# A change to a kernel

A Trainium2 kernel in raw Bass. Each change is traced through the code before it is run; then its result is given, and at the end why.

## The inputs

From the reference program:

~~~python
kernel_name = 'mk_vit_tower_cls_d2_tok_img2048_r4_7a0588'
~~~

The reference program's inputs, by name, type and shape:

~~~text
x: float32 [16, 128, 64, 2]
cls_tok: float32 [1, 1, 512]
L0_tok_log_dt: float32 [128, 2]
L0_tok_Lambda: float32 [64, 2]
L0_attn_W_in: float32 [512, 64]
L0_attn_W_fwd: float32 [64, 128]
L0_attn_W_bwd: float32 [64, 128]
L0_attn_W_out: float32 [128, 512]
L0_attn_gamma: float32 [512]
L0_attn_beta: float32 [512]
L0_ffn_gate_w: float32 [8, 512]
L0_ffn_w_gate: float32 [8, 256, 512]
L0_ffn_w_up: float32 [8, 256, 512]
L0_ffn_w_down: float32 [8, 512, 256]
L0_ffn_sh_gate: float32 [512, 512]
L0_ffn_sh_up: float32 [512, 512]
L0_ffn_sh_down: float32 [512, 512]
L0_ffn_se_gate_w: float32 [1, 512]
L1_attn_Wq: float32 [32, 512]
L1_attn_Wk: float32 [32, 512]
L1_attn_Wog: float32 [512, 512]
L1_attn_Wig: float32 [512, 512]
L1_attn_g_weight: float32 [512]
L1_ffn_gate_w: float32 [8, 512]
L1_ffn_w_gate: float32 [8, 512, 352]
L1_ffn_w_up: float32 [8, 512, 352]
L1_ffn_w_down: float32 [8, 352, 512]
L1_ffn_sw_gate: float32 [512, 1408]
L1_ffn_sw_up: float32 [512, 1408]
L1_ffn_sw_down: float32 [1408, 512]
L1_ffn_shared_gate_w: float32 [512, 1]
~~~

## The kernel

This version passes the check below. Parts that the changes do not touch are left out, as marked.

~~~python
from contextlib import ExitStack
import concourse.bass as bass
import numpy as np
from concourse import mybir
F32 = mybir.dt.float32
F32R = mybir.dt.float32r
I32 = mybir.dt.int32
U32 = mybir.dt.uint32
ALU = mybir.AluOpType
ACT = mybir.ActivationFunctionType
AX = mybir.AxisListType
P = 128
NB = 16
# ... lines 14 to 16 left out
D = 512
KD = D // P
T = NB + 1
NCOL = NB * NH
NTOK = NB * (NH + 1)
SEQ = NH + 1
NQ = 4
QC = 512
LN_EPS = 1e-5
# ... lines 26 to 28 left out
HC = 16
# ... lines 30 to 33 left out
class Chain:
    def __init__(self, eng, sem, base=0):
        self.eng, self.sem, self.base, self.n = eng, sem, base, 0
    def put(self, ins):
        self.n += 1
        ins.then_inc(self.sem, 1)
    def wait(self):
        self.eng.wait_ge(self.sem, self.base + self.n)
    def link(self, ins):
        self.put(ins)
        self.wait()
def looped(eng, n, body):
    body(0)
    if n > 1:
        with eng.Fori(1, n) as i:
            body(i)
# ... lines 50 to 55 left out
class Arena:
    def __init__(self, tensor, at=0, origin=0):
        self.tensor, self.at, self.origin = tensor, at, origin
    def take(self, *shape, rows=P, dt=F32):
        size = int(np.prod(shape))
        flat = self.tensor[0:rows, self.at - self.origin:self.at - self.origin + size]
        self.at += size + size % 2
        assert self.at - self.origin <= self.tensor.shape[1], self.at
        if dt != F32:
            flat = flat.bitcast(dt)
        if len(shape) == 1:
            return flat
        names = [f"d{k}" for k in range(len(shape))]
        return flat.rearrange(f"p ({' '.join(names)}) -> p {' '.join(names)}",
                              **{n: s for n, s in zip(names[1:], shape[1:])})
def tokenizer(nc, sem, sb, ps, d, h0, hb, h_in):
    a = Arena(sb)
    HH, NG = NH // 2, 3
# ... lines 74 to 86 left out
    nr, ni, dr, di, xr, xi, s0, s1, inv = (a.take(HH) for _ in range(9))
# ... lines 88 to 94 left out
    LO, HI = slice(0, NS), slice(NS, P)
# ... lines 96 to 112 left out
    def sync(sp):
        for k, half in enumerate((LO, HI)):
# ... lines 115 to 122 left out
        def spread(to, half, src, frm, k, s):
            cols = slice(2 * HC * (k % 2), 2 * HC * (k % 2) + 2 * HC)
            sp.dma_start(tab[half, to, 2 * HC * k:2 * HC * (k + 1), :], src[frm, cols, :]).then_inc(s, 16)
# ... lines 126 to 137 left out
        def load(half):
            for u in range(2):
                sp.wait_ge(stored[u], 16 * TI * (2 if half == LO else 4))
            for g in range(NQ):
                sp.dma_start(hb[half, 4 * g:4 * g + 4, :], h0[4 * g:4 * g + 4, half, :].rearrange("b p d -> p b d")).then_inc(h_in[g], 16)
# ... lines 143 to 151 left out
    def vector(v):
# ... lines 153 to 168 left out
        c.link(v.scalar_tensor_tensor(out=dt, in0=ep, scalar=1.0, in1=es, op0=ALU.add, op1=ALU.mult))
# ... lines 170 to 175 left out
        c.link(v.scalar_tensor_tensor(out=ktf, in0=kc[:, 1, 0:NK], scalar=pos[:, 0:1], in1=kc[:, 0, 0:NK], op0=ALU.mult, op1=ALU.add))
# ... lines 177 to 181 left out
        c.put(v.tensor_tensor(fb, dim, fa, ALU.subtract))
        c.link(v.tensor_scalar(p1, fa, V1, None, ALU.mult))
        c.link(v.tensor_scalar(t0, p1, MAGIC, None, ALU.add))
        c.link(v.scalar_tensor_tensor(out=t0, in0=t0, scalar=-MAGIC, in1=p1, op0=ALU.add, op1=ALU.subtract))
        c.put(v.tensor_scalar(p1, t0, -1.0, None, ALU.mult))
        c.link(v.tensor_scalar(q, fb, V2, None, ALU.mult))
        c.put(v.scalar_tensor_tensor(out=q, in0=fa, scalar=V3, in1=q, op0=ALU.mult, op1=ALU.add))
        c.link(v.tensor_scalar(t0, fb, V1, None, ALU.mult))
        c.link(v.scalar_tensor_tensor(out=t0, in0=fa, scalar=V2, in1=t0, op0=ALU.mult, op1=ALU.add))
# ... lines 191 to 194 left out
        c.link(v.tensor_tensor(flo, p1, fhi, ALU.subtract))
# ... lines 196 to 198 left out
        c.link(v.tensor_tensor(fhi, fhi, t0, ALU.subtract))
        def args(out, mm, mmk, kk, ph):
            c.link(v.tensor_scalar(out, mmk, ph, MAGIC, ALU.add, ALU.add))
            c.link(v.scalar_tensor_tensor(out=out, in0=out, scalar=-MAGIC, in1=mm, op0=ALU.add, op1=ALU.subtract))
            c.link(v.scalar_tensor_tensor(out=out, in0=out, scalar=-ph, in1=kk, op0=ALU.add, op1=ALU.subtract))
# ... lines 204 to 218 left out
        for n, t in enumerate((re, im)):
            v.wait_ge(sines, n + 2)
            c.put(v.tensor_tensor(t, t, ke, ALU.mult))
        c.wait()
# ... lines 223 to 227 left out
        c.link(v.scalar_tensor_tensor(out=em, in0=es, scalar=-1.0, in1=em, op0=ALU.add, op1=ALU.add))
# ... lines 229 to 237 left out
        c.put(v.scalar_tensor_tensor(out=xr, in0=dr, scalar=lam[:, 0:1], in1=s0, op0=ALU.mult, op1=ALU.subtract))
        c.link(v.scalar_tensor_tensor(out=xi, in0=dr, scalar=lam[:, 1:2], in1=s1, op0=ALU.mult, op1=ALU.add))
        c.put(v.tensor_tensor(s0, xr, xr, ALU.mult))
        c.link(v.tensor_tensor(s1, xi, xi, ALU.mult))
        c.link(v.scalar_tensor_tensor(out=s0, in0=s0, scalar=1e-7, in1=s1, op0=ALU.add, op1=ALU.add))
        c.link(v.reciprocal(inv, s0))
        for out, g, h, w, x, op in ((cr, nr, xr, ni, xi, ALU.add), (ci, ni, xr, nr, xi, ALU.subtract)):
# ... lines 245 to 253 left out
        c.put(v.tensor_tensor(car, ta, tb, ALU.subtract))
        c.link(v.scalar_tensor_tensor(out=ncai, in0=ncai, scalar=-1.0, in1=ncar, op0=ALU.mult, op1=ALU.subtract))
        v.tensor_tensor(ncar, tb, ta, ALU.subtract).then_inc(tabr, 1)
        v.wait_ge(w_in, 64)
        for k in range(NHC):
            u = k % 2
            hh = slice(k * HC, (k + 1) * HC)
# ... lines 261 to 266 left out
            for b in range(2):
                h8 = slice(k * HC + b * H8, k * HC + (b + 1) * H8)
                o8 = slice(b * H8, (b + 1) * H8)
# ... lines 270 to 274 left out
    def gpsimd(g):
        for k in range(NHC):
            u = k % 2
            hh = slice(k * HC, (k + 1) * HC)
# ... lines 279 to 294 left out
    def scalar(s):
        s.wait_ge(ker, 1)
        s.activation(ke, ke, ACT.Exp).then_inc(sines, 1)
        for n, t in enumerate((re, im)):
            s.wait_ge(arg, n + 1)
            s.activation(t, t, ACT.Sin, scale=-TWO_PI).then_inc(sines, 1)
        for n, t in enumerate((sm[4], sm[3])):
            s.wait_ge(arg, n + 3)
            s.activation(t, t, ACT.Sin, scale=-TWO_PI).then_inc(sines, 1)
        def factors(k):
# ... lines 305 to 308 left out
            hh = slice(k * HC, (k + 1) * HC)
# ... lines 310 to 334 left out
def tile_rows(t):
    return NB if isinstance(t, int) and t == T - 1 else P
def over_tiles(eng, body):
    def pair(i):
        for u in range(2):
            body(2 * i + u, u)
    looped(eng, NB // 2, pair)
    body(T - 1, 0)
def each_tile(body):
    for t in range(T):
        body(t, t % 2)
def early(t):
    return isinstance(t, int) and t < 2
class Norm:
    def __init__(self, arena, chain_sem):
        self.stats = arena.take(T, 6)
# ... lines 351 to 356 stand in the diff
        return Chain(v, self.sem, self.count)
    def closed(self, c):
        self.count += c.n
    def take_stats(self, v, x, t):
        r = tile_rows(t)
        v.bn_stats(self.stats[0:r, t, :], x[0:r, t, :]).then_inc(self.sem, 1)
    def clear(self, v):
        c = self.chain(v)
        c.link(v.memset(self.mv, 1.0))
        self.closed(c)
    def solve(self, v, eps=LN_EPS):
        c = self.chain(v)
        c.n += T
        c.wait()
        for t in range(T):
            r = tile_rows(t)
            c.put(v.bn_aggr(self.mv[0:r, t, :], self.stats[0:r, t, :]))
        c.wait()
        self.newton(v, c, self.mv[:, :, 1], 1.0, eps)
        self.closed(c)
    def solve_some(self, v, c, tiles, eps=LN_EPS):
        c.wait()
        for t in tiles:
            r = tile_rows(t)
            c.put(v.bn_aggr(self.mv[0:r, t, :], self.stats[0:r, t, :]))
# ... lines 382 to 387 stand in the diff
        c.link(v.tensor_scalar(b, var, scale, eps, ALU.mult, ALU.add))
        c.link(v.tensor_scalar(y.bitcast(I32), b.bitcast(I32), 1, None, ALU.arith_shift_right))
        c.link(v.tensor_scalar(y.bitcast(I32), y.bitcast(I32), -1.0, float(0x5F3759DF), ALU.mult, ALU.add))
        for _ in range(3):
            c.link(v.tensor_tensor(a, y, y, ALU.mult))
            c.link(v.scalar_tensor_tensor(out=a, in0=a, scalar=-0.5, in1=b, op0=ALU.mult, op1=ALU.mult))
            c.link(v.scalar_tensor_tensor(out=y, in0=a, scalar=1.5, in1=y, op0=ALU.add, op1=ALU.mult))
    def apply(self, v, out, x, t):
        r = tile_rows(t)
        return v.tensor_scalar(out[0:r, t, :], x[0:r, t, :], self.mv[0:r, t, 0:1], self.rstd[0:r, bass.ds(t, 1)],
                               ALU.subtract, ALU.mult)
TURN_BANKS = (0, 1, 6, 7)
def turn_tile(t_eng, ps_bank, xn, t, ident):
    r = tile_rows(t)
    for k in range(KD):
        ins = t_eng.transpose(ps_bank[:, k * r:(k + 1) * r], xn[0:r, t, k * P:(k + 1) * P], ident[0:r, 0:r])
    return ins
def turned_out(s_eng, ps_bank, xnT, t):
# ... lines 406 to 412 stand in the diff
    wd, wg = a.take(P), a.take(P)
    wout, gam, bet = a.take(D), a.take(D), a.take(D)
    zb, db, gb, hs = (a.take(NB, SEQ) for _ in range(4))
    F = (lambda x: x.rearrange("p b s -> p (b s)"))
    zf, df, gf, hf = F(zb), F(db), F(gb), F(hs)
    NC, CW = 6, NTOK // 6
    HALF = P // 2
    y_solved = []
    GROUPS = (range(0, 4), range(4, 10), range(10, T))
    YORDER = [NB] + list(range(NB))
# ... lines 423 to 428 stand in the diff
    zp, zr = sem("scan_z_products"), sem("scan_z_ready")
    op, dr, gr = sem("scan_gate_products"), sem("scan_delta_ready"), sem("scan_gate_ready")
    sc = sem("scan_states")
    outp, yr = sem("scan_out_products"), sem("scan_y_ready")
    hbr, hr, tch = sem("scan_h_plus_beta"), g.h_ready, sem("scan_scaled_y")
    ctr = sem("scan_centred_y")
    def chunks(eng, body):
        looped(eng, NC // 2, lambda i: (body(2 * i, 0), body(2 * i + 1, 1)))
    def sync(sp):
        sp.dma_start(hb[0:NB, NB, :], d["cls"]).then_inc(h_in[NQ], 16)
        sp.dma_start(ident, d["ident"]).then_inc(w_in, 16)
        for k in range(2):
            sp.dma_start(win[:, :, k * HALF:(k + 1) * HALF], d["W_in"].rearrange("(k p) n -> p k n", p=P)).then_inc(w_in, 16)
        sp.wait_ge(wz, 2)
        for k, w in enumerate((d["W_fwd"], d["W_bwd"])):
            s = slice(k * HALF, (k + 1) * HALF)
# ... lines 445 to 447 left out
        sp.dma_start(gam, d["gamma"].partition_broadcast(P)).then_inc(w_fb, 16)
        sp.dma_start(bet, d["beta"].partition_broadcast(P)).then_inc(w_fb, 16)
    def vector(v):
        v.wait_ge(h_in[0], 32)
        norm.clear(v)
        c = norm.chain(v)
        for tiles in GROUPS:
            for t in tiles:
                if t % NQ == 0:
                    v.wait_ge(h_in[t // NQ], 16 if t == NB else 32)
                norm.take_stats(v, hb, t)
                c.n += 1
            norm.solve_some(v, c, tiles)
            for t in tiles:
                norm.apply(v, xn, hb, t).then_inc(xr, 1)
        def gates(c, u):
            v.wait_ge(op, c + 1)
            cols = bass.ds(c * CW, CW)
            v.tensor_tensor(gf[:, cols], ps[:, 6 + u, 0:CW], zf[:, cols], ALU.mult).then_inc(gr, 1)
        chunks(v, gates)
        v.wait_ge(dr, NC)
        v.memset(db[0:HALF, :, 0], 0.0).then_inc(sc, 1)
        v.memset(db[HALF:P, :, SEQ - 1], 0.0).then_inc(sc, 1)
# ... lines 471 to 474 left out
        v.wait_ge(xr, T)
        v.wait_ge(w_fb, 16 * 7)
        stats_at, aggr_at = {}, {}
        def y_stats(n):
            r = tile_rows(n)
            v.wait_ge(outp, YORDER.index(n) + 1)
            c.put(v.bn_stats(norm.stats[0:r, n, :], ps[0:r, y_bank(n), :]))
            stats_at[n] = c.base + c.n
        def y_mean(n):
            r = tile_rows(n)
            v.wait_ge(norm.sem, stats_at[n])
            c.put(v.bn_aggr(norm.mv[0:r, n, :], norm.stats[0:r, n, :]))
            aggr_at[n] = c.base + c.n
        def y_gamma(n):
            r = tile_rows(n)
# ... lines 490 to 495 stand in the diff
            if 1 <= i <= T:
# ... lines 497 to 528 stand in the diff
        p.memset(wg, 0.0).then_inc(wz, 1)
        p.wait_ge(w_fb, 16 * 7)
        p.wait_ge(xr, T)
        for n in YORDER:
            r = tile_rows(n)
            p.tensor_tensor(hb[0:r, n, :], hb[0:r, n, :], bet[0:r], ALU.add).then_inc(hbr, 1)
        p.wait_ge(hbr, T)
        for k, n in enumerate(lent):
            r = tile_rows(n)
            p.wait_ge(ctr, k + 1)
            p.tensor_tensor(hb[0:r, n, :], yb[0:r, n, :], hb[0:r, n, :], ALU.add).then_inc(tch, 1)
    def scalar(s):
        for n in range(T):
            s.wait_ge(turned, n + 1)
            turned_out(s, ps[:, TURN_BANKS[n % 4], :], xnT, n).then_inc(tev, 1)
        for q in range(NQ):
            s.wait_ge(zp, q + 1)
            s.activation(zb[:, 4 * q:4 * q + 4, 1:SEQ], ps[:, 2 + q, :].rearrange("p (b n) -> p b n", b=4), ACT.Copy).then_inc(zr, 1)
        s.wait_ge(zp, NQ + 1)
        s.activation(zb[:, :, 0], ps[:, 6, 0:NB], ACT.Copy).then_inc(zr, 1)
        def deltas(c, u):
# ... lines 550 to 558 stand in the diff
        def project(cols, w, bank):
            for k in range(KD):
                mm = t.matmul(ps[:, bank, 0:w], win[:, k, :], xnT[:, k, cols], start=(k == 0), stop=(k == KD - 1))
            mm.then_inc(zp, 1)
        for n in range(T):
            t.wait_ge(xr, n + 1)
            if n >= 4:
                t.wait_ge(tev, n - 3)
            turn_tile(t, ps[:, TURN_BANKS[n % 4], :], xn, n, ident).then_inc(turned, 1)
            if n == 7:
                project(slice(0, QC), QC, 2)
        t.wait_ge(tev, T)
        for q in range(1, NQ):
            project(slice(q * QC, (q + 1) * QC), QC, 2 + q)
        project(slice(NCOL, NTOK), NB, 6)
        t.wait_ge(zr, NQ + 1)
        t.wait_ge(w_fb, 16 * 7)
        def gates(c, u):
            if not early(c):
                t.wait_ge(dr, c - 1)
                t.wait_ge(gr, c - 1)
            cols = bass.ds(c * CW, CW)
            t.matmul(ps[:, 4 + u, 0:CW], wd, zf[:, cols], start=True, stop=True)
            t.matmul(ps[:, 6 + u, 0:CW], wg, zf[:, cols], start=True, stop=True).then_inc(op, 1)
        chunks(t, gates)
        t.wait_ge(sc, 4)
        for i, n in enumerate(YORDER):
            if i >= 8:
                t.wait_ge(yr, i - 7)
            r = tile_rows(n)
            y = ps[0:r, y_bank(n), :]
            t.matmul(y, hs[:, :, 0] if n == NB else hs[:, n, 1:SEQ], wout, start=True, stop=False)
            t.matmul(y, ident[0:r, 0:r], xn[0:r, n, :], start=False, stop=True).then_inc(outp, 1)
    def done(sp):
        sp.wait_ge(hr, KEPT)
# ... lines 594 to 599 stand in the diff
SF = P
NU = NQ + 1
# ... lines 602 to 608 stand in the diff
    FR = [min(P, F - P * f) for f in range(NF)]
    GW, DW = KD * 2 * F, NF * D
    EW = GW + DW
    SGW = KD * 2 * SF
    ex = g.experts[:, 0:NE * EW].rearrange("p (e w) -> p e w", e=NE)
    exg, exd = (lambda e, k, j, w: ex[:, e, k * 2 * F + j:k * 2 * F + j + w]), (lambda e, f, r: ex[0:r, e, GW + f * D:GW + (f + 1) * D])
    r = Arena(g.rounded, g.y_at, g.y_at)
    xnL = r.take(KD, NTOK)
    wrh, wrl = r.take(KD, NE + 1), r.take(KD, NE + 1)
    r.at = g.scratch_at - KD * NTOK
    xnT = r.take(KD, NTOK)
    whl = r.take(2, 2, SGW + D)
    hid, hidc = r.take(2, 2, QC), r.take(2, RC)
    assert r.at == g.high_at
    w = Arena(g.high, g.high_at, g.high_at)
    wraw = w.take(SGW + D)
    scT = g.high[0:NE + 1, w.at - g.high_at:w.at - g.high_at + NTOK]
    sil, silc = w.take(2, QC), w.take(RC)
    b = Arena(g.high, max(g.xn_at + NE * EW, g.high_at), g.high_at)
    xgT, esil, ehid, ehT = b.take(2, KD, P), b.take(2, F), b.take(2, F), b.take(2, NF, P)
    a = Arena(g.high, max(b.at, w.at - 2 * QC - RC + NTOK), g.high_at)
    ey = a.take(2, D)
    xg = a.take(2, D)
    lg, oh0, oh1, t8, mm8 = (a.take(T, NE) for _ in range(5))
    sg, m1, m2, wt = a.take(T), a.take(T), a.take(T), a.take(2, T)
    cnt, base, incl, one8 = (a.take(NE) for _ in range(4))
# ... lines 635 to 637 left out
    cmp = Arena(g.high, w.at, g.high_at).take(NTILE * NE).rearrange("p (t e) -> p t e", e=NE)
    etab = a.take(NTILE)
    eti = a.take(NTILE, dt=I32)
    a.at = max(a.at, g.high_at + GLA_HIGH)
# ... lines 642 to 644 left out
    xd, slots, hd = dram["xn"], dram["slots"], dram["h"]
# ... lines 646 to 664 left out
    def load_block(sp, name2, dst_g, dst_d, b, s):
        sp.dma_start(dst_g, d[name2 + "_gate_up"][b].rearrange("p k f -> p (k f)")).then_inc(s, 16)
        full = NF if FR[-1] == P else NF - 1
        sp.dma_start(dst_d(slice(0, P), 0, full), d[name2 + "_down"][b, 0:full * P, :].rearrange("(f p) n -> p f n", p=P)).then_inc(s, 16)
        if full < NF:
            sp.dma_start(dst_d(slice(0, FR[-1]), full, NF), d[name2 + "_down"][b, full * P:F, :].unsqueeze(1)).then_inc(s, 16)
    def load_expert(sp, e, s):
        load_block(sp, name, ex[:, e, 0:GW], lambda r, f0, f1: ex[r, e, GW + f0 * D:GW + f1 * D].rearrange("p (f n) -> p f n", n=D), e, s)
    def sync(sp):
# ... lines 674 to 676 left out
        for dst, src in ((valid, d["valid"]), (tri, d["before"]), (ones, d["ones"])):
# ... lines 678 to 682 left out
        before(sp)
        shared(0)
        sp.dma_start(slots, d["spare_slots"].bitcast(U32)).then_inc(zs, 16)
        sp.wait_ge(xr, T)
        sp.dma_start(xd_rows[1:SEQ], xn[:, 0:NB, :]).then_inc(xs, 16)
        sp.dma_start(xd_rows[0], xn[0:NB, NB, :]).then_inc(xs, 16)
# ... lines 689 to 691 left out
        sp.dma_start(xd[SPARE:, :], xn[:, 0, :]).then_inc(xs, 16)
        sp.dma_start(hd[SPARE:, :], xn[:, 0, :]).then_inc(xs, 16)
# ... lines 694 to 706 left out
        with sp.Fori(3, NSH) as b:
# ... lines 708 to 710 left out
        for q in range(NQ):
            sp.wait_ge(acc, (NSH - 1) * T + max(unit_rank(t) for t in range(4 * q, 4 * q + 4)) + 1)
            sp.dma_start(hd_rows[1:SEQ, 4 * q:4 * q + 4], hb[:, 4 * q:4 * q + 4, :]).then_inc(hst, 16)
        sp.wait_ge(acc, NSH * T)
        sp.dma_start(hd_rows[0], hb[0:NB, NB, :]).then_inc(hst, 16)
        sp.wait_ge(dn, NSH * T)
# ... lines 717 to 724 left out
    def blocks(eng, body):
        pairs = (NSH - 2) // 2
# ... lines 727 to 730 left out
        for b in range(2 * pairs + 1, NSH):
# ... lines 732 to 736 left out
    def score_bank(q):
        return 4 + q if q < NQ else 2
    def unit_cols(m):
        if m == 0:
            return slice(NTOK - RC, NTOK)
        return slice((m - 1) * QC, min(m * QC, NTOK - RC))
    def unit_tiles(m, late=None):
        tiles = list(range(4 * (m - 1), min(4 * m, NB - 1))) + ([NB - 1, NB] if m == 1 else [])
        return tiles if late is None else tiles[2:] if late else tiles[:2]
# ... lines 746 to 760 left out
    def is_last(b):
        return isinstance(b, int) and b == NSH - 1
    def vector(v):
        if made is None:
            norm.solve(v)
        def lo(t, u):
            v.wait_ge(tev, t + 1)
            r = tile_rows(t)
            src = ps[:, u, 0:KD * r].rearrange("p (k n) -> p k n", k=KD)
            cols = slice(NCOL, NTOK) if r == NB else bass.ds(t * P, P)
            v.tensor_tensor(xnL[:, :, cols], src, xnT[:, :, cols], ALU.subtract).then_inc(xl, 1)
        def ready(t):
            if made is None:
                norm.apply(v, xn, hb, t).then_inc(xr, 1)
        for t in range(3):
            ready(t)
        def quarter(q):
            for j in range(4):
                ready(4 * q + j + 3)
                lo(4 * q + j, j)
                if made is not None:
                    made[0](4 * q + j)
            if is_first(q):
                v.wait_ge(r_in, 7 * 16)
                v.wait_ge(wrr, 1)
                v.tensor_tensor(wrl, wr, wrh, ALU.subtract).then_inc(wrr, 1)
        if made is None:
            looped(v, NQ - 1, quarter)
        else:
            for q in range(NQ - 1):
                quarter(q)
# ... lines 792 to 796 left out
        def split(b, u):
            v.wait_ge(whr, b + 1)
            v.tensor_tensor(whl[:, u, 1], wraw, whl[:, u, 0], ALU.subtract).then_inc(wlr, 1)
        split(0, 0)
        c = norm.chain(v)
# ... lines 802 to 807 left out
        c.wait()
# ... lines 809 to 819 left out
        c.link(v.tensor_tensor(wt[:, 0, :], m1, m2, ALU.subtract))
        v.tensor_tensor(wt[:, 1, :], m2, m1, ALU.subtract).then_inc(rt, 1)
        for oh in (oh0, oh1):
            c.put(v.tensor_tensor(oh, oh, wide(valid), ALU.mult))
        c.wait()
# ... lines 825 to 828 left out
        def segments():
# ... lines 830 to 835 left out
            c.link(v.tensor_tensor(upto, upto, in_tile, ALU.subtract))
# ... lines 837 to 840 left out
        def slots_of():
            c.link(v.tensor_tensor(base, incl, cnt, ALU.subtract))
            c.link(v.tensor_scalar(base, base, float(P), None, ALU.mult))
            v.wait_ge(rt, RANKED)
            c.link(v.tensor_tensor(mm8, mm8, bc(base.unsqueeze(1), 1, T), ALU.add))
            for j, oh in enumerate((oh0, oh1)):
# ... lines 847 to 853 left out
        def tile_experts():
# ... lines 855 to 857 left out
            norm.closed(c)
        ROUTING = {("mul", 1): segments, ("lo", 1): slots_of, ("early", 1): tile_experts}
        def block(b, u):
            for what, m in DVE_STEPS:
                if what == "mul":
                    v.wait_ge(silr, b * NU + m + 1)
                    v.tensor_tensor(unit_sil(m), unit_sil(m), unit_banks(m)[1], ALU.mult).then_inc(mulr, 1)
                elif what == "lo":
                    v.wait_ge(hir, b * NU + m + 1)
                    v.tensor_tensor(unit_hid(m, 1), unit_sil(m), unit_hid(m, 0), ALU.subtract).then_inc(hidr, 1)
                elif what == "split":
                    if not is_last(b):
                        split(b + 1, 1 - u)
                elif m < NU - 1:
                    adds(b, m, unit_tiles(m, what == "late"))
                elif not is_first(b):
                    adds(b - 1, m, unit_tiles(m, what == "late"))
                if is_first(b) and (what, m) in ROUTING:
                    ROUTING[what, m]()
        def adds(b, m, tiles):
            for t in tiles:
                rows, r = tile_rows(t), unit_rank(t)
# ... lines 880 to 882 left out
                v.scalar_tensor_tensor(out=hb[0:rows, t, :], in0=ps[0:rows, 4 + r % 3, :], scalar=sg[0:rows, t:t + 1],
                                       in1=hb[0:rows, t, :], op0=ALU.mult, op1=ALU.add).then_inc(acc, 1)
        blocks(v, block)
        adds(NSH - 1, NU - 1, unit_tiles(NU - 1))
# ... lines 887 to 914 left out
    def e_up(u):
        return ps[:, u, F:2 * F] if 2 * F <= QC else ps[:, 2 * u + 1, 0:F]
    def e_gate(u):
        return ps[:, u, 0:F] if 2 * F <= QC else ps[:, 2 * u, 0:F]
    def tiles_1_on(eng, body):
# ... lines 920 to 922 left out
        looped(eng, NTILE // 2 - 1, pair)
    def gpsimd(p):
# ... lines 925 to 927 left out
        def scatter(t, u):
            r = tile_rows(t)
# ... lines 930 to 936 left out
        for t in range(NTILE + LAG):
# ... lines 938 to 942 left out
            if t >= LAG:
                o = t - LAG
                p.wait_ge(eyr, o + 1)
                if o:
                    p.wait_ge(yst[1 - o % 2], 16 * ((o + 1) // 2))
                else:
                    p.wait_ge(hst, 16 * (NQ + 1))
                p.indirect_dma_start(out=hd, out_offset=bass.IndirectOffsetOnAxis(ap=idx_u[:, o, 0:1], axis=0),
                                     in_=ey[:, o % 2], in_offset=None, compute_op=ALU.add).then_inc(yst[o % 2], 16)
    def scalar(s):
        def turn(t, u):
            s.wait_ge(turned, t + 1)
            turned_out(s, ps[:, u, :], xnT, t).then_inc(tev, 1)
        def split(b, u):
            s.wait_ge(w_in, 32 * (b + 1))
# ... lines 958 to 970 stand in the diff
            s.wait_ge(scp, q + 1)
            cols, w = (slice(NCOL, NTOK), NB) if q == NQ else (slice(q * QC, (q + 1) * QC), QC)
            s.activation(scT[:, cols], ps[0:NE + 1, score_bank(q), 0:w], ACT.Copy).then_inc(scr, 1)
        s.wait_ge(rt, DIFFERENCES)
        s.activation(tab[:, :, :, 1].rearrange("p t j -> p j t"), wt, ACT.Sigmoid).then_inc(sgm, 1)
        s.activation(sg, sg, ACT.Sigmoid).then_inc(sgm, 1)
        def block(b, u):
            for what, m in ACT_STEPS:
                if what == "silu":
                    s.wait_ge(gu, b * NU + m + 1)
                    if not (is_first(b) and m < 3):
                        s.wait_ge(hidr, unit_before(b, m))
                    s.activation(unit_sil(m), unit_banks(m)[0], ACT.Silu).then_inc(silr, 1)
                elif what == "hi":
# ... lines 985 to 1003 left out
        rows_turned(1, 1)
        tiles_1_on(s, lambda t, u: (silu(t, u), rows_turned(t + 1, 1 - u)))
        silu(NTILE - 1, 1)
    def tensor(t):
        def split_products(out, lhs, rhs, ks):
            for k in range(ks):
                for i, (x, y) in enumerate(((0, 0), (0, 1), (1, 0))):
                    mm = t.matmul(out, lhs(k, x), rhs(k, y), start=(k == 0 and i == 0),
                                  stop=(k == ks - 1 and i == 2))
            return mm
        xT = (xnT, xnL)
        wrs = (wrh, wrl)
        def scores(q):
# ... lines 1017 to 1023 stand in the diff
            turn_tile(t, ps[:, n % 4, :], xn, n, ident).then_inc(turned, 1)
            if n == 7:
                t.wait_ge(wrr, 2)
            if n % 4 == 3 and n > 4:
                scores((n - 7) // 4)
        t.wait_ge(tev, T)
        t.wait_ge(xl, T)
        for q in range(NQ - 1, NU):
            scores(q)
        for n in range(T):
            r = tile_rows(n)
            t.wait_ge(scr, n // 4 + 1)
            cols = slice(NCOL, NTOK) if r == NB else slice(n * P, (n + 1) * P)
            t.transpose(ps[0:r, 3, 16 * n:16 * n + NE + 1], scT[:, cols], ident[0:NE + 1, 0:NE + 1]).then_inc(rp, 1)
# ... lines 1038 to 1042 left out
        def block(b, u):
# ... lines 1044 to 1047 left out
            for m in range(1, NU):
# ... lines 1049 to 1052 left out
                if m > 1:
                    before = [(b, u, tile) for tile in unit_tiles(m - 1)]
                elif is_first(b):
                    before = []
                else:
                    before = [(b - 1, 1 - u, tile) for tile in unit_tiles(NU - 1)]
                step = 0
                for j in range(2):
                    for k in range(KD):
                        for i, (x, y) in enumerate(PARTS):
# ... lines 1063 to 1068 left out
                            if before and step in (16, 20):
                                down(*before.pop(0))
                for args in before:
# ... lines 1072 to 1074 left out
        def down(b, u, tile):
            rows, r = tile_rows(tile), unit_rank(tile)
# ... lines 1077 to 1088 left out
        for tile in unit_tiles(NU - 1):
            down(NSH - 1, (NSH - 1) % 2, tile)
# ... lines 1091 to 1097 left out
        def gate_up(n, u):
# ... lines 1099 to 1103 left out
            if 2 * F <= QC:
                for k in range(KD):
                    mm = t.matmul(ps[:, u, 0:2 * F], xgT[:, u, k], exg(e, k, 0, 2 * F), start=(k == 0), stop=(k == KD - 1))
            else:
                for j in range(2):
                    for k in range(KD):
                        mm = t.matmul(ps[:, 2 * u + j, 0:F], xgT[:, u, k], exg(e, k, j * F, F), start=(k == 0), stop=(k == KD - 1))
# ... lines 1111 to 1126 left out
        t.wait_ge(acc, NSH * T)
# ... lines 1128 to 1142 left out
def gla_layer(nc, sem, sb, ps, d, hd, h_in, h_got, g, before, stored, xr_next, rest):
    hb, ident, norm = g.h, g.ident, g.norm
    KH, BL, NBL, NG = 32, 32, 4, 4
    ROWS3 = 2 * KH + NB
    xn = Arena(g.low).take(T, D)
    raw = Arena(g.gla_raw, g.y_at, g.y_at)
    wqk, wog, wig = raw.take(KD, 2 * KH), raw.take(KD, D), raw.take(KD, D)
    mask = raw.take(P)
    f = Arena(g.gla_rounded, raw.at, raw.at)
    wo, wi = f.take(2, KD, D), f.take(2, KD, D)
    xT = f.take(2, 2, KD, P)
    atcF, xc3, xwc3, accF = f.take(NB, P), f.take(D), f.take(D), f.take(NG * P)
    a = Arena(sb, f.at)
    kb = a.take(NBL, NG, SEQ)
    qr, sq, kk, av, bv, pv = (a.take(NG, SEQ) for _ in range(6))
    kcz, own, ss, xg16 = a.take(NBL, ROWS3), a.take(NB), a.take(T), a.take(KD, NB)
    assert a.at <= g.high_at
    a = Arena(g.high, g.high_at, g.high_at)
    xg = a.take(2, KD, QC)
    sg, pb, xw, ats, junk, gw = a.take(2, D), a.take(2, D), a.take(2, D), a.take(2, P), a.take(D), a.take(D)
    F = (lambda x: x.rearrange("p b s -> p (b s)"))
    w_in, wsp = sem("gla_weights_loaded"), sem("gla_weights_split")
    xr, turned, tev, xl = sem("gla_xn_ready"), sem("gla_turned"), sem("gla_xnT_ready"), sem("gla_xnT_lo_ready")
# ... lines 1166 to 1172 left out
    hr = sem("gla_h_ready")
    ORDER = [NB] + list(range(NB))
# ... lines 1175 to 1178 left out
    bands = [slice(KH * q, KH * q + KH) for q in range(NG)]
    rows_of = (lambda n: NB if n == NB else P)
    def sync(sp):
        before(sp)
# ... lines 1183 to 1189 left out
        sp.dma_start(hb[0:NB, NB, :], hd_rows[0]).then_inc(h_in[NQ], 16)
        for q in range(NQ):
            sp.dma_start(hb[:, 4 * q:4 * q + 4, :], hd_rows[1:SEQ, 4 * q:4 * q + 4]).then_inc(h_in[q], 16)
    def vector(v):
        c = norm.chain(v)
# ... lines 1195 to 1198 left out
        c.put(v.memset(own, 0.0))
        v.memset(xc3[0:ROWS3].bitcast(F32), 0.0).then_inc(c3, 1)
        v.memset(xwc3[0:ROWS3].bitcast(F32), 0.0).then_inc(c3, 1)
        c.wait()
        for j in range(3):
            c.put(v.tensor_copy(own[KH * j:KH * j + NB], ident[KH * j:KH * j + NB, KH * j:KH * j + NB]))
        for tiles in GROUPS:
            for n in tiles:
                if n % NQ == 0:
                    v.wait_ge(h_in[n // NQ], h_got[n // NQ] + 16)
                norm.take_stats(v, hb, n)
                c.n += 1
            norm.solve_some(v, c, tiles)
            for n in tiles:
                norm.apply(v, xn, hb, n).then_inc(xr, 1)
        v.wait_ge(xr, 1)
        v.wait_ge(c3, 4)
        v.tensor_tensor(xc3[KH:KH + NB], xn[0:NB, NB, :], xc3[0:NB], ALU.subtract).then_inc(c3, 1)
        v.wait_ge(wsp, 2)
        for w, to in ((wog, wo), (wig, wi)):
            v.tensor_tensor(to[:, 1], w, to[:, 0], ALU.subtract).then_inc(wsp, 1)
        def low_part(j):
# ... lines 1221 to 1223 left out
            v.tensor_tensor(xT[:, j % 2, 1, :, 0:r], ps[:, TB2[j % 2], 0:KD * r].rearrange("p (k n) -> p k n", k=KD),
                            xT[:, j % 2, 0, :, 0:r], ALU.subtract).then_inc(xl, 1)
        def cls_xw():
            v.wait_ge(xwr, 1)
            v.wait_ge(c3, 7)
            v.tensor_tensor(xwc3[KH:KH + NB], ps[0:NB, XW_BANK, :], xwc3[0:NB], ALU.subtract).then_inc(c3, 1)
# ... lines 1230 to 1233 left out
        starts = slice(1, SEQ, BL)
# ... lines 1235 to 1237 left out
        c.link(v.tensor_tensor_scan(F(pv), F(av), F(bv), 0.0, ALU.mult, ALU.add))
        low_part(1)
        c.link(v.reciprocal(F(av), F(pv)))
# ... lines 1241 to 1249 left out
        for q, band in enumerate(bands):
            for j in range(3):
                at = KH * j + NG * q
                c.put(v.tensor_copy(kcz[band, :, at:at + NG], kb[band, :, :, 0]))
        c.wait()
# ... lines 1255 to 1266 left out
        def cls_attention():
            v.wait_ge(atcr, 1)
            v.tensor_tensor(accF[2 * KH:ROWS3], ps[2 * KH:ROWS3, ACC_BANK, :], accF[2 * KH:ROWS3], ALU.subtract).then_inc(atcr, 1)
            v.wait_ge(atcr, 2)
            spread = bc(accF[0:ROWS3].rearrange("p (b n) -> p b n", b=NG).unsqueeze(1), 1, NG)
            mine = bc(own[0:ROWS3].rearrange("p (q b) -> p q b", b=NG).unsqueeze(3), 3, P)
# ... lines 1273 to 1282 left out
        def roots(js):
            cols = slice(js[0], js[-1] + 1)
            norm.newton(v, c, ss[:, cols], 1.0 / D, LN_EPS, cols)
        def into_h(j):
# ... lines 1287 to 1289 left out
            v.scalar_tensor_tensor(out=hb[0:r, n, :], in0=xn[0:r, n, :], scalar=norm.rstd[0:r, j:j + 1], in1=hb[0:r, n, :], op0=ALU.mult, op1=ALU.add).then_inc(hr, 1)
            v.wait_ge(hr, j + 1)
            norm.take_stats(v, hb, n)
            c.n += 1
        def solved(js):
            tiles = [ORDER[j] for j in js]
            for some in ([NB], tiles[1:]) if NB in tiles else (tiles,):
                norm.solve_some(v, c, some)
        def next_xn(j):
            norm.apply(v, xn, hb, ORDER[j]).then_inc(xr_next, 1)
        after = {j: [] for j in range(T)}
        for first, last in ((0, 4), (4, 8), (8, 12), (12, 15)):
            js = range(first, last)
            after[last] += [(roots, js), *((into_h, j) for j in js[:2])]
            after[last + 1] += [*((into_h, j) for j in js[2:]), (solved, js)]
            after[min(last + 2, T - 1)] += [(next_xn, j) for j in js]
        masked(0)
        cls_attention()
        for j in range(T):
# ... lines 1309 to 1314 left out
            for what, x in after[j]:
                what(x)
        gated(T - 1)
        js = range(T - 2, T)
        def last(k):
            if k == 1:
                roots(js)
            elif k == 3 or k == 4:
                into_h(js[k - 3])
            elif k == 6:
                solved(js)
            elif k == 7:
                for j in js:
                    next_xn(j)
                norm.closed(c)
        rest.append(last)
    def gpsimd(p):
        p.wait_ge(w_in, 5 * 16)
        for j, n in enumerate(ORDER):
# ... lines 1334 to 1337 left out
            p.tensor_tensor(xn[0:r, n, :], pb[0:r, j % 2], gw[0:r], ALU.mult).then_inc(gwr, 1)
    def scalar(s):
# ... lines 1340 to 1353 left out
        def band_cls():
            s.wait_ge(qk, 1)
            for q, band in enumerate(bands):
                cols = slice(NG * q, NG * q + NG)
                s.activation(qr[band, :, 0], ps[0:KH, CLS_BANK, cols], ACT.Copy).then_inc(bnd, 1)
                s.activation(kk[band, :, 0], ps[KH:2 * KH, CLS_BANK, cols], ACT.Sigmoid).then_inc(bnd, 1)
# ... lines 1360 to 1364 left out
        for i in range(T):
            turn(i)
            if i == 3:
                band_cls()
                for to in (xc3[0:NB], xc3[2 * KH:ROWS3]):
                    if to is not None:
                        s.wait_ge(c3, 2)
                        s.activation(to, xn[0:NB, NB, :], ACT.Copy).then_inc(c3, 1)
# ... lines 1373 to 1378 left out
        s.activation(av, kk, ACT.Sigmoid, scale=-1.0).then_inc(bnd, 1)
# ... lines 1380 to 1417 left out
    def tensor(t):
# ... lines 1419 to 1425 left out
        for i, n in enumerate(ORDER):
            t.wait_ge(xr, i + 1)
            if i >= 3:
                t.wait_ge(tev, i - 2)
            turn_tile(t, ps[:, TB1[i % 3], :], xn, n, ident).then_inc(turned, 1)
# ... lines 1431 to 1436 left out
        def turn(j):
# ... lines 1438 to 1442 left out
            turn_tile(t, ps[:, TB2[j % 2], :], xn, ORDER[j], ident).then_inc(turned, 1)
        def rows_by(j, w, out, stop):
            r = rows_of(ORDER[j])
            for k in range(KD):
                for i, (x, y) in enumerate(PARTS):
# ... lines 1448 to 1484 left out
        def outs(j):
            n = ORDER[j]
            u, r, last = j % 2, rows_of(n), n == NB
# ... lines 1488 to 1493 left out
            mm = t.matmul(ps[0:r, O_BANKS[u], :], ats[0:r, u, 0:r], xn[0:r, n, :], start=True, stop=last)
            if not last:
# ... lines 1496 to 1498 left out
            mm = t.matmul(ps[0:r, G_BANKS[u], :], ats[0:r, u, 0:r], xw[0:r, u], start=False, stop=last)
            if not last:
# ... lines 1501 to 1521 left out
ROUNDED = 2 * KD * NTOK + 448 + 4 * (2 * KD * P + D) + 4 * QC + 2 * RC
GLA_RAW = KD * 64 + 2 * KD * D + P
GLA_ROUNDED = 2 * 2 * KD * D + 4 * KD * P + NB * P + 3 * D
EXPERTS = NE * (KD * 2 * 352 + 3 * D)
GLA_HIGH = 2 * KD * QC + 3 * 2 * D + 2 * P + 2 * D
HELD = T * D + P + 14 * T + 8
WORDS = 51 * 1024 - HELD - HELD % 8
class Shared:
    def __init__(self, nc, sem, held, arena):
        kept = Arena(held)
        self.h = kept.take(T, D)
        self.ident = kept.take(P)
        self.norm = Norm(kept, sem("norm_chain"))
        self.xn_at = arena.at
        self.xn = arena.take(T, D)
        self.y_at = arena.at
        self.y = arena.take(T, D)
        self.xnT = arena.take(KD, NTOK)
        self.scratch_at = arena.at
        self.h_ready = sem("h_after_scan")
        self.high_at = self.y_at + ROUNDED
    def look_through(self, nc, base):
        def over(name, start, end, dt=F32):
            return nc.alloc_sbuf_tensor_at(name, [P, end - start], dt, offset=base + 4 * start)
# ... lines 1546 to 1551 left out
def tower(nc, d, out):
    with ExitStack() as ctx:
        def sem(name):
            return ctx.enter_context(nc.semaphore(name))
        held = ctx.enter_context(nc.sbuf_tensor("held", [P, HELD], F32))
        base = -(-nc.sbuf_base // 32) * 32
        sb = ctx.enter_context(nc.sbuf_tensor("sb", [P, WORDS], F32))
        ps = ctx.enter_context(nc.psum_tensor("ps", [P, 8, 512], F32))
        h0 = nc.dram_tensor("tokens", (NB, NH, D), F32).ap()
        dram = {"xn": nc.dram_tensor("xn_rows", (SPARE + P, D), F32).ap(),
                "slots": nc.dram_tensor("slot_tokens", (NSLOT, 2), U32).ap(),
                "h": nc.dram_tensor("h_rows", (SPARE + P, D), F32).ap()}
        arena = Arena(sb)
# ... lines 1565 to 1577 stand in the diff
        def _(sp):
            tok[0](sp)
            scan[0](sp)
            ffn0[0](sp)
            gla[0](sp)
            ffn1[0](sp)
            ffn1[5](sp)
            rows = out.rearrange("b s d -> (b s) d")
            for q in range(NQ):
                part = slice(q * NTOK // NQ, (q + 1) * NTOK // NQ)
                sp.dma_start(rows[part, :], dram["h"][part, :]).then_inc(h_out, 16)
            sp.wait_ge(h_out, 16 * NQ)
        @block.vector
        def _(v):
            tok[1](v)
            scan[1](v)
            ffn0[1](v)
            gla[1](v)
            ffn1[1](v)
        @block.gpsimd
        def _(p):
            tok[2](p)
            scan[2](p)
            ffn0[2](p)
            gla[2](p)
            ffn1[2](p)
        @block.scalar
        def _(s):
            tok[3](s)
            scan[3](s)
            ffn0[3](s)
            gla[3](s)
            ffn1[3](s)
        @block.tensor
        def _(t):
            tok[4](t)
            scan[4](t)
            ffn0[4](t)
            gla[4](t)
            ffn1[4](t)
def laid_out(i):
# ... lines 1619 to 1628 left out
    def router(gate, shared):
        return np.concatenate([gate.T, shared.reshape(D, 1)], axis=1).reshape(KD, P, -1).transpose(1, 0, 2)
    T01 = (0, 2, 1)
    a = {
# ... lines 1633 to 1644 left out
        "ffn0_sh_down": f["L0_ffn_sh_down"].T.reshape(4, P, D),
# ... lines 1646 to 1652 left out
        "ffn1_sh_down": f["L1_ffn_sw_down"].reshape(11, P, D),
        "iota_tiles": np.arange(NTILE, dtype=np.float32),
        "valid": np.arange(T * P).reshape(T, P).T < NTOK,
        "before": np.triu(np.ones((P, P)), 1),
        "ones": np.ones((P, P)),
        "cls": np.broadcast_to(f["cls_tok"][0], (NB, D)),
# ... lines 1659 to 1669 left out
def kernel(**inputs):
# ... lines 1671 to 1677 left out
    out = nc.dram_tensor("out", (NB, SEQ, D), F32, kind="ExternalOutput").ap()
# ... lines 1679 to 1681 left out
~~~

## The check

Each version is built for the chip and then run in the instruction-level simulator with its race detector on. The run must end, and the outputs must be finite and agree with the reference within bounds. A version can fail by a data race, a semaphore race, a deadlock, NaN or inf, wrong values, a read of memory that it has not written, or a refusal by the build. The simulator fills memory that was never written with NaN and refuses most reads of bytes that still belong to an earlier tile.

## Change 1, to the kernel above

~~~diff
--- before.py
+++ after.py
@@ -351,6 +351,7 @@
         self.mv = arena.take(T, 2)
         self.rstd = arena.take(T)
         self.half = arena.take(T, 2)
+        self.shift = arena.take(T)
         self.sem = chain_sem
         self.count = 0
     def chain(self, v):
@@ -382,6 +383,11 @@
         c.wait()
         cols = slice(tiles[0], tiles[-1] + 1)
         self.newton(v, c, self.mv[:, cols, 1], 1.0, eps, cols)
+    def shifts(self, v, c, cols):
+        c.link(v.scalar_tensor_tensor(out=self.shift[:, cols], in0=self.mv[:, cols, 0], scalar=-1.0, in1=self.rstd[:, cols], op0=ALU.mult, op1=ALU.mult))
+    def scaled(self, s, out, x, t):
+        r = tile_rows(t)
+        return s.activation(out[0:r, t, :], x[0:r, t, :], ACT.Identity, bias=self.shift[0:r, t:t + 1], scale=self.rstd[0:r, t:t + 1])
     NEWTON = 12
     def newton(self, v, c, var, scale, eps, cols=slice(0, T)):
         y, a, b = self.rstd[:, cols], self.half[:, cols, 0], self.half[:, cols, 1]
@@ -406,7 +412,7 @@
     r = tile_rows(t)
     dst = xnT[:, :, NCOL:NTOK] if r == NB else xnT[:, :, bass.ds(t * P, P)]
     return s_eng.activation(dst, ps_bank[:, 0:KD * r].rearrange("p (k n) -> p k n", k=KD), ACT.Copy)
-def scan_layer(nc, sem, sb, ps, d, h_in, g, at):
+def scan_layer(nc, sem, sb, ps, d, h_in, g, at, rest, solved):
     a = Arena(sb, at)
     hb, xn, xnT, yb, ident, norm = g.h, g.xn, g.xnT, g.y, g.ident, g.norm
     win = a.take(KD, P)
@@ -423,6 +429,9 @@
     KEPT = 7
     FREED = T - KEPT
     own, lent = YORDER[FREED:], YORDER[:FREED]
+    OWN, ALL = slice(own[0], own[-1] + 1), slice(0, T)
+    FIRST, REST = slice(0, own[0]), slice(own[0], T)
+    SOLVED_AT = {6: ALL, 11: slice(4, own[0])}
     y_bank = (lambda n: YORDER.index(n) % 8)
     wz, w_in, w_fb = sem("scan_zeroed"), sem("scan_weights_loaded"), sem("scan_block_weights_loaded")
     xr, turned, tev = sem("scan_xn_ready"), sem("scan_turned"), sem("scan_xnT_ready")
@@ -490,6 +499,23 @@
             y = ps[0:r, y_bank(n), :]
             v.wait_ge(norm.sem, aggr_at[n])
             v.scalar_tensor_tensor(out=y if n in own else yb[0:r, n, :], in0=y, scalar=norm.mv[0:r, n, 0:1], in1=gam[0:r], op0=ALU.subtract, op1=ALU.mult).then_inc(yr, 1)
+        def lent_stats(k):
+            v.wait_ge(tch, k + 1)
+            norm.take_stats(v, hb, lent[k])
+            c.n += 1
+        def h_own(k):
+            n = own[k]
+            v.scalar_tensor_tensor(out=hb[:, n, :], in0=ps[:, y_bank(n), :], scalar=norm.rstd[:, n:n + 1], in1=hb[:, n, :], op0=ALU.mult, op1=ALU.add).then_inc(hr, 1)
+        def own_stats(k):
+            v.wait_ge(hr, k + 1)
+            norm.take_stats(v, hb, own[k])
+            c.n += 1
+        def aggregated(tiles):
+            c.wait()
+            for n in tiles:
+                r = tile_rows(n)
+                c.put(v.bn_aggr(norm.mv[0:r, n, :], norm.stats[0:r, n, :]))
+            c.wait()
         for i in range(T + 2):
             if i < T:
                 y_stats(YORDER[i])
@@ -497,32 +523,39 @@
                 y_mean(YORDER[i - 1])
             if i >= 2:
                 y_gamma(YORDER[i - 2])
+            if i in SOLVED_AT:
+                c.wait()
+                norm.newton(v, c, norm.mv[:, SOLVED_AT[i], 1], 1.0, LN_EPS, SOLVED_AT[i])
+                y_solved.append(c.base + c.n)
+            if i >= T - 3:
+                lent_stats(i - T + 3)
+        for k in range(5, FREED):
+            lent_stats(k)
         c.wait()
-        norm.newton(v, c, norm.mv[:, :, 1], 1.0, LN_EPS)
-        norm.closed(c)
-        y_solved.append(norm.count)
+        norm.newton(v, c, norm.mv[:, OWN, 1], 1.0, LN_EPS, OWN)
+        aggregated(lent[1:])
+        norm.newton(v, c, norm.mv[:, FIRST, 1], 1.0, LN_EPS, FIRST)
+        norm.shifts(v, c, FIRST)
+        solved.append(c.base + c.n)
         v.wait_ge(hbr, T)
         v.wait_ge(yr, T)
-        def h_own(k):
-            n = own[k]
-            r = tile_rows(n)
-            v.scalar_tensor_tensor(out=hb[0:r, n, :], in0=ps[0:r, y_bank(n), :], scalar=norm.rstd[0:r, n:n + 1], in1=hb[0:r, n, :], op0=ALU.mult, op1=ALU.add).then_inc(hr, 1)
-        def own_stats(k):
-            v.wait_ge(hr, k + 1)
-            norm.take_stats(v, hb, own[k])
-        def lent_stats(k):
-            v.wait_ge(tch, k + 1)
-            norm.take_stats(v, hb, lent[k])
-        h_own(0)
-        h_own(1)
-        own_stats(0)
-        todo = [(own_stats, k) if h else (h_own, k + 1) for k in range(1, KEPT) for h in range(2) if h or k + 1 < KEPT]
-        for k in range(FREED):
-            lent_stats(k)
-            what, i = todo.pop(0)
-            what(i)
-        for what, i in todo:
-            what(i)
+        def last(k):
+            if 1 <= k <= 3:
+                h_own(2 * k - 2)
+                h_own(2 * k - 1)
+            if k == 4:
+                h_own(KEPT - 1)
+            if 2 <= k <= 4:
+                own_stats(2 * k - 4)
+                own_stats(2 * k - 3)
+            if k == 5:
+                own_stats(KEPT - 1)
+                aggregated([*own, NB])
+                norm.newton(v, c, norm.mv[:, REST, 1], 1.0, LN_EPS, REST)
+                norm.shifts(v, c, REST)
+                solved.append(c.base + c.n)
+                norm.closed(c)
+        rest.append(last)
     def gpsimd(p):
         p.wait_ge(h_in[0], 32)
         p.memset(wd, 0.0).then_inc(wz, 1)
@@ -550,9 +583,10 @@
             s.wait_ge(op, c + 1)
             s.activation(df[:, bass.ds(c * CW, CW)], ps[:, 4 + u, 0:CW], ACT.Sigmoid).then_inc(dr, 1)
         chunks(s, deltas)
-        s.wait_ge(norm.sem, y_solved[0])
-        for n in lent:
+        for k, n in enumerate(lent):
             r = tile_rows(n)
+            s.wait_ge(norm.sem, y_solved[0 if k < 5 else 1])
+            s.wait_ge(yr, k + 1)
             s.activation(yb[0:r, n, :], yb[0:r, n, :], ACT.Copy, scale=norm.rstd[0:r, n:n + 1]).then_inc(ctr, 1)
     def tensor(t):
         t.wait_ge(w_in, 3 * 16)
@@ -594,6 +628,7 @@
         sp.wait_ge(tch, FREED)
     return sync, vector, gpsimd, scalar, tensor, done
 NE = 8
+SOLVED_FIRST = 9
 NTILE = (2 * NTOK + NE * (P - 1)) // P
 NSLOT = NTILE * P
 SPARE = NTOK
@@ -602,7 +637,7 @@
 RC = P + NB
 def by_sequence(rows):
     return rows[0:NTOK, :].rearrange("(b s) d -> s b d", s=SEQ)
-def ffn_layer(nc, sem, sb, ps, d, dram, g, name, F, NSH, before, xr, made):
+def ffn_layer(nc, sem, sb, ps, d, dram, g, name, F, NSH, before, xr, made, solved):
     hb, ident, norm = g.h, g.ident, g.norm
     xn = Arena(g.low).take(T, D)
     NF = -(-F // P)
@@ -958,13 +993,25 @@
             if not (isinstance(b, int) and b < 2):
                 s.wait_ge(dn, b * T - T)
             s.activation(whl[:, u, 0], wraw, ACT.Copy).then_inc(whr, 1)
+        def apply(t):
+            if solved is not None and t < T:
+                s.wait_ge(norm.sem, solved[0 if t < SOLVED_FIRST else 1])
+                norm.scaled(s, xn, hb, t).then_inc(xr, 1)
         def quarter(q):
             for j in range(4):
                 turn(4 * q + j, j)
+                if solved is not None:
+                    apply(4 * q + j + 2)
             if is_first(q):
                 s.wait_ge(r_in, 7 * 16)
                 s.activation(wrh, wr, ACT.Copy).then_inc(wrr, 1)
-        looped(s, NQ, quarter)
+        if solved is None:
+            looped(s, NQ, quarter)
+        else:
+            for t in range(2):
+                apply(t)
+            for q in range(NQ):
+                quarter(q)
         turn(NB, 0)
         split(0, 0)
         for q in range(NU):
@@ -1017,7 +1064,7 @@
             cols, w = (slice(NCOL, NTOK), NB) if q == NQ else (slice(q * QC, (q + 1) * QC), QC)
             split_products(ps[0:NE + 1, score_bank(q), 0:w], lambda k, p: wrs[p][:, k, :], lambda k, p: xT[p][:, k, cols], KD).then_inc(scp, 1)
         for n in range(T):
-            t.wait_ge(xr, min(n + 1 + (made is not None), T))
+            t.wait_ge(xr, min(n + 1 + (solved is None), T))
             if n >= 4:
                 t.wait_ge(tev, n - 3)
                 t.wait_ge(xl, n - 3)
@@ -1565,13 +1612,13 @@
         g = Shared(nc, sem, held, arena)
         g.look_through(nc, base)
         h_in = [sem(f"h_loaded{q}") for q in range(NQ + 1)]
-        gla_rest = []
+        scan_rest, scan_solved, gla_rest = [], [], []
         xn_ready = [sem(f"ffn{k}_xn_ready") for k in range(2)]
         tok = tokenizer(nc, sem, sb, ps, d, h0, g.h, h_in)
-        scan = scan_layer(nc, sem, sb, ps, d, h_in, g, g.scratch_at)
-        ffn0 = ffn_layer(nc, sem, sb, ps, d, dram, g, "ffn0", 256, 4, scan[5], xn_ready[0], None)
+        scan = scan_layer(nc, sem, sb, ps, d, h_in, g, g.scratch_at, scan_rest, scan_solved)
+        ffn0 = ffn_layer(nc, sem, sb, ps, d, dram, g, "ffn0", 256, 4, scan[5], xn_ready[0], scan_rest, scan_solved)
         gla = gla_layer(nc, sem, sb, ps, d, dram["h"], h_in, [32] * NQ + [16], g, lambda sp: sp.wait_ge(ffn0[6], NTILE), ffn0[5], xn_ready[1], gla_rest)
-        ffn1 = ffn_layer(nc, sem, sb, ps, d, dram, g, "ffn1", 352, 11, lambda sp: sp.wait_ge(gla[5], 5), xn_ready[1], gla_rest)
+        ffn1 = ffn_layer(nc, sem, sb, ps, d, dram, g, "ffn1", 352, 11, lambda sp: sp.wait_ge(gla[5], 5), xn_ready[1], gla_rest, None)
         h_out = sem("h_stored")
         block = ctx.enter_context(nc.Block())
         @block.sync
~~~

### Trace

1. Hunks in order.
- `Norm`: new `shift` of T words in `held`.
- `shifts` (VectorE, writes `shift`) and `scaled` (ScalarE `Identity` with bias and scale pointers) are added.
- `scan_layer` gains `rest` and `solved`, plus `OWN`, `FIRST`, `REST`, `SOLVED_AT`.
- `lent_stats`, `h_own` and `own_stats` move up, and `aggregated` is new. Newton for y is split at i=6 and i=11 and for `OWN`. The final adds into `hb` of the seven own tiles move into `last(k)`, appended to `rest`.
- Scan ScalarE: each lent tile waits on `y_solved[0 or 1]` and on `yr`.
- `SOLVED_FIRST = 9`; `ffn_layer` gains `solved`.
- ffn ScalarE: `apply(t)` makes `xn` for ffn0 and increments `xr`.
- ffn TensorE: the lead on `xr` now depends on `solved is None`.
- `tower`: ffn0 gets `scan_rest, scan_solved`; ffn1 gets `gla_rest, None`.

2. Space in `held`. `Norm` takes 102 + 34 + 18 + 34 + 18 = 206 words, odd sizes rounded up. `HELD` allows 14*17 + 8 = 246 beyond `h` and `ident`. It fits.

3. Tracing order of the Python lists. `scan[1](v)` runs before `ffn0[1](v)`, so `made[0]` exists. The scalar block is traced after the vector block, so `y_solved` and `solved` are filled: `y_solved` by i=6 and i=11, `solved[0]` in the scan, `solved[1]` in `last(5)`, called in ffn0's quarter 1. `norm.closed(c)` runs there too, before ffn0's `c = norm.chain(v)`. The counts stay consistent.

4. Tile sets. `YORDER` is 16,0,...,15; `FREED` is 10. So `lent` is 16,0..8 and `own` is 9..15. `FIRST` is 0..8, `REST` 9..16, matching `SOLVED_FIRST = 9`. At i=6 the means of `YORDER[0..5]` (16,0..4) exist, which covers lent k<5 (16,0..3). At i=11 means up to index 10 exist, and `slice(4, 9)` covers lent k=5..9. The first ALL solve also touches unfinished columns, but `mv` was set by `clear` and the first norm, and those columns are solved again.

5. Do the rewrites of `rstd` meet ScalarE's reads? The i=11 solve writes columns 4..8; lent k<5 read 16,0..3. `OWN` is disjoint from lent. The `FIRST` solve follows `lent_stats(k)`, which waits `tch`, itself behind `ctr`. Those reads are finished by then.

6. Does the early `lent_stats(0)` at i=14 deadlock? It needs `tch` 1, hence `ctr` 1, hence `y_solved[0]` and `yr` 1, all issued before by VectorE, and `hbr` T from GpSimd, which needs only `w_fb` and `xr`. No cycle appears.

7. Operands. `scaled` takes [r,1] SBUF bias and scale, which the Trainium skill's ScalarE page allows; the identity is hb*rstd - mean*rstd, as wanted. `shift` is written by `shifts(FIRST)` before `solved[0]` and by `shifts(REST)` before `solved[1]`. Its bytes are written before any read.

8. ffn0 progress. ScalarE does `apply(0)`, `apply(1)`, then `turn(0)`, `apply(2)`, and so on. TensorE's n-th turn needs `xr` n+1, already applied by then. `apply(9)` stands after `turn(7)` and needs `last(5)`, after `lo(5)`, which needs `tev` 6. No cycle among these lines. `before(sp)` waits `hr` 7, reached at `last(4)` in quarter 1, while quarter 0 ends with `r_in` at 112; whether all seven loads stand before `before(sp)` is in left-out lines, so this is left open.

9. Now the moved PSUM read. `y_gamma` leaves an own tile in PSUM: `out=y if n in own`. With `y_bank = YORDER.index(n) % 8`, tile 9 (index 10) is in bank 2, tile 10 in 3, 11 in 4, 12 in 5, 13 in 6, 14 in 7, tile 15 (index 16) in bank 0. `h_own` reads `ps[:, y_bank(n), :]`. Before the change all `h_own` calls preceded ffn0's first `ready`, on the same engine, so ffn0's turns came after. Where are they now? `last(1)` does tiles 9 and 10 after `lo(1)`; `last(2)` tiles 11 and 12; `last(3)` 13 and 14; `last(4)` tile 15 after `lo(4)`.

10. What holds ffn0's TensorE off those banks? Its loop is `t.wait_ge(xr, min(n + 1 + (solved is None), T))`, then for n>=4 `tev` and `xl`, then `turn_tile(t, ps[:, n % 4, :], ...)`. No wait on `hr` is in it. `xr` comes from `apply`, which for t<9 waits only for `solved[0]`, a count reached before any `h_own` is issued.

11. First trips. `apply(0)` passes, `xr`=1, and turn 0 writes bank 0, where tile 15's y still lies. Turn 1 writes bank 1, which is free. After `turn(0)` ScalarE runs `apply(2)`, `xr`=3, and turn 2 writes bank 2, where tile 9's y waits. VectorE meanwhile does `lo(0)`, `last(0)` (nothing), `lo(1)` behind `tev` 2, then `h_own(0)` reading bank 2. `tev` 2 comes from `turn(1)` after `apply(2)`; TensorE's turn 2 and VectorE's `h_own(0)` share no semaphore. Turn 3 into bank 3 against `h_own(1)` is the same. The Trainium skill's PSUM page says two engines on the same bank and quadrant collide and that the hardware does not arbitrate, so only a semaphore could order these.

12. Bank 0, middle trip. `lo(4)` waits `tev` 5, so turns 0 and 4 have both overwritten bank 0 before `h_own(6)` reads it. That read gets transposed `xn` in place of tile 15's y on every schedule, so wrong values follow too. Turn 8 into bank 0 needs `xl` 5, given by `lo(4)` before `h_own(6)`, so it also races with that read. Later, `scores(0)` at n=7 writes `score_bank(0)` = 4, where tile 11 is read by `h_own(2)` in `last(2)`; turn 7 needs `xl` 4, whose `lo(3)` is issued after `last(2)`, and the read is only earlier in issue.

13. Could a left-out line rescue it? The changed hunk and the following context print the whole TensorE loop from its `for` through `turn_tile`, and both layers receive the same `ps`. No printed line remaps the banks.

14. Weighing. The new access at fault is `h_own` reading banks 2, 3 and 0 while ffn0's turns write them. The unordered pair at bank 2 is met first and a race detector reports it; the overwritten tile 15 would give wrong values in the output comparison. The forecast is a data race, with wrong values as the second candidate.

Verdict before the run: it fails with a data race (chance of passing: 5 in 100).

### Result

The version failed with a data race.

~~~text
PsumBankConflict: PSUM bank conflict (core 0): DVE READ(ps) and the earlier PE WRITE(ps) both use PSUM bank 2, partitions 0-31, and nothing orders them: the earlier instruction is PE instruction #274 and engine DVE is only synchronized with PE instructions through #270.
Prior Instruction I-5747 :  PE Matmult out=[dt.float32@ps_set+1408:[[4096, 128], [1, 128]]] in=[dt.float32@held_set+8704:[[9078, 128], [1, 128]], dt.float32@moe_xn_49_set+1408:[[8704, 128], [1, 128]]] start_tensor_calc=True stop_tensor_calc=True is_transpose=True tile_size=(128, 128) tile_position=(0, 0)  update:S[ffn0_turned]++1
Current Instruction I-1135 : DVE TensorScalarPtr out=[dt.float32@held_set+4608:[[9078, 128], [1, 512]]] in=[dt.float32@ps_set+1024:[[4096, 128], [1, 512]], dt.float32@held_set+8977:[[9078, 128], [1, 1]], dt.float32@held_set+4608:[[9078, 128], [1, 512]]] op0=AluOpType.mult reverse0=False op1=AluOpType.add reverse1=False apply_transpose=False is_tensor_scalar_addr=False is_scalar_tensor_tensor=True is_tensor_tensor_scan=False negate_second_output=False  update:S[h_after_scan]++1
~~~

## Trying a fix

Step 11 found it: the message's DVE read at `ps_set+1024` is `h_own(0)` on bank 2; PE #274, counted by `ffn0_turned`, is turn 2, beyond the synchronized #270. Banks 2, 3 and 0 (step 12) must be emptied before `solved[0]` admits the turns.

~~~diff
--- before.py
+++ after.py
@@ -430,4 +430,5 @@
     FREED = T - KEPT
     own, lent = YORDER[FREED:], YORDER[:FREED]
+    own_order = [own[0], own[1], own[-1], *own[2:-1]]
     OWN, ALL = slice(own[0], own[-1] + 1), slice(0, T)
     FIRST, REST = slice(0, own[0]), slice(own[0], T)
@@ -505,9 +506,9 @@
             c.n += 1
         def h_own(k):
-            n = own[k]
+            n = own_order[k]
             v.scalar_tensor_tensor(out=hb[:, n, :], in0=ps[:, y_bank(n), :], scalar=norm.rstd[:, n:n + 1], in1=hb[:, n, :], op0=ALU.mult, op1=ALU.add).then_inc(hr, 1)
         def own_stats(k):
             v.wait_ge(hr, k + 1)
-            norm.take_stats(v, hb, own[k])
+            norm.take_stats(v, hb, own_order[k])
             c.n += 1
         def aggregated(tiles):
@@ -534,16 +535,17 @@
         c.wait()
         norm.newton(v, c, norm.mv[:, OWN, 1], 1.0, LN_EPS, OWN)
+        v.wait_ge(hbr, T)
+        v.wait_ge(yr, T)
+        for k in range(3):
+            h_own(k)
         aggregated(lent[1:])
         norm.newton(v, c, norm.mv[:, FIRST, 1], 1.0, LN_EPS, FIRST)
+        v.wait_ge(hr, 3)
         norm.shifts(v, c, FIRST)
         solved.append(c.base + c.n)
-        v.wait_ge(hbr, T)
-        v.wait_ge(yr, T)
         def last(k):
-            if 1 <= k <= 3:
-                h_own(2 * k - 2)
-                h_own(2 * k - 1)
-            if k == 4:
-                h_own(KEPT - 1)
+            if 1 <= k <= 2:
+                h_own(2 * k + 1)
+                h_own(2 * k + 2)
             if 2 <= k <= 4:
                 own_stats(2 * k - 4)
~~~

Tiles 9, 10 and 15 leave banks 2, 3 and 0 before `shifts` completes `solved[0]`, so every turn follows those reads. Banks 4 to 7 are read in `last(1)` and `last(2)`; `last(3)` waits for `hr` 4 before `wrr` 2 admits `scores(0)`, and later scores follow `last(4)`. Statistics use the same order, and `hr` still reaches 7, now inside quarter 0. A fault in left-out loads or aliases, hidden so far, is the main risk. Chance of passing: 82 in 100.

The patched version passed the check.

The run confirms the order: it passed with tiles 9, 10 and 15 read before `solved[0]`; no chip run was made. The patch cures the fault and gives up the overlap of three `h_own` calls with ffn0's turns. The cause's "must be emptied before `solved[0]`" is too strong: TensorE could wait on `hr` itself, given tile 15's read ahead of turn 0. The new order of tiles in `last(k)` was not tested alone.

## Why change 1 failed

The deciding rule, from the message and the PSUM page, is that two engines on one bank and quadrant need ordering. Before the change, `own_stats` waited for every `h_own`, and ffn0's `norm.solve(v)` and `norm.apply` followed on VectorE; their `xr` gated the turns. A chip would be harmed (not run): the hardware does not arbitrate, and turns 0 and 4 overwrite tile 15's y.

The trace in hindsight. Step 11 decided it, naming the printed pair; steps 9 and 10 supplied the bank map and the missing wait. One claim is false, at the end of step 12: the read of tile 11 in bank 4 is not only earlier in issue than `scores(0)`. At n=7 TensorE first runs `t.wait_ge(wrr, 2)`, and VectorE issues its increment of `wrr` after `last(3)`, whose `own_stats(2)` waits `hr` 3, so `h_own(2)` has finished by then.

Step 8 left open whether the `r_in` loads stand before `before(sp)`; those lines are left out, and the race stopped the failing version before it could tell. The patched version no longer turns on it, since `hr` reaches 7 in `last(2)`, before VectorE waits for `r_in`. Its pass therefore does not settle the point for the failing version. The failing run had already made turn 0's write to bank 0, since `lo(1)` stands behind `tev` 2, but it stopped at `h_own(0)`, before step 12's read by `h_own(6)`; the patched version reads tile 15 before turn 0.

To carry over. When reads of PSUM results are deferred past the increments that let another engine reuse the banks, or those increments move to another engine, list the banks still holding live data and check that each new writer is ordered, directly or through other waits, after the deferred read.
